# A change to a kernel

A Trainium2 kernel in raw Bass. Each change is traced through the code before it is run; then its result is given, and at the end why.

## The inputs

From the reference program:

~~~python
kernel_name = 'mk_vit_tower_cls_d1_tok_img256_r4_d1f86f'
~~~

The reference program's inputs, by name, type and shape:

~~~text
x: float32 [64, 64, 64, 1]
cls_tok: float32 [1, 1, 64]
L0_tok_p_w: float32 [3, 32]
L0_tok_p_b: float32 [32]
L0_tok_fw1: float32 [4, 32, 32, 12, 12, 2]
L0_tok_fw2: float32 [4, 32, 32, 12, 12, 2]
L0_tok_w_w: float32 [4, 32, 32]
L0_tok_w_b: float32 [4, 32]
L0_tok_bn_g: float32 [4, 32]
L0_tok_bn_b: float32 [4, 32]
L0_tok_q_w: float32 [32, 1]
L0_tok_q_b: float32 [1]
L0_attn_kln_weight: float32 [8, 1, 8]
L0_attn_kln_bias: float32 [8, 1, 8]
L0_attn_vln_weight: float32 [8, 1, 8]
L0_attn_vln_bias: float32 [8, 1, 8]
L0_ffn_router_w: float32 [8, 64]
L0_ffn_w1: float32 [8, 64, 64]
L0_ffn_b1: float32 [8, 64]
L0_ffn_w2: float32 [8, 64, 64]
L0_ffn_b2: float32 [8, 64]
~~~

## The kernel

This version passes the check below. Parts that the changes do not touch are left out, as marked.

~~~python
import numpy as np
import concourse.bass as bass
from concourse import mybir
from contextlib import ExitStack
BATCH, SIDE, CHANNELS, LAYERS = 64, 64, 32, 4
KX_HALF, KY = 12, 12
KX = 2 * KX_HALF
KYH = KY // 2
POSITIONS = SIDE * SIDE
SAMPLES = BATCH * POSITIONS
QUAD = 4
QUADS = BATCH // QUAD
FEATURE_ROWS = 3
FEATURED = 28
PASSES = LAYERS - 1
# ... lines 16 to 18 left out
DIM = HEADS * HEAD_DIM
# ... lines 20 to 31 left out
    for half in range(2):
# ... lines 33 to 37 left out
    for half in range(2):
# ... lines 39 to 65 left out
def shape_tables():
# ... lines 67 to 71 left out
    average = (p[:, None] % 32 == p[None, :] % 32).astype(np.float32) / QUAD
# ... lines 73 to 88 left out
def tower_kernel(nc, images, p_rows, p_cols, mode_w, conv_w, conv_t, layer_cols, q_cols, cls_tok, head_rows,
# ... lines 90 to 104 left out
    with ctx:
        def sem(name):
            return ctx.enter_context(nc.semaphore(name))
        def sems(name, n=2):
            return [sem(f"{name}{i}") for i in range(n)]
# ... lines 110 to 114 left out
        ps = ctx.enter_context(nc.psum_tensor("ps", [128, 8, 512], fp32))
        view = lambda at, n: arena[:, at:at + n]
        A_MODES = 0
        A_RING = A_MODES + BATCH * KY * KX_HALF
        A_OUT = A_RING + HELD * 768
        A_P = A_OUT + 2 * POSITIONS
        A_G = A_P + POSITIONS
# ... lines 122 to 125 left out
        half = lambda tile, h: tile[:, 2048 * h:2048 * h + 2048]
# ... lines 127 to 141 left out
        part = view(A_OUT + POSITIONS, 48 * CHANNELS).rearrange("p (k c) -> p k c", c=CHANNELS)
# ... lines 143 to 153 left out
        stream = [*buf_b, *buf_a, view(A_MODES, POSITIONS), view(A_MODES + POSITIONS, POSITIONS), view(A_P, POSITIONS)]
# ... lines 155 to 166 left out
        ident, average, image_of = masks[:, 0:128], masks[:, 128:256], masks[:, 256:288]
# ... lines 168 to 180 left out
        energy = take(3 * KY + 2)
        sums_oo, sums_ox = energy[:, 0:KY], energy[:, KY:3 * KY]
        lone_energy, other_energy = energy[:, 3 * KY:3 * KY + 1], energy[:, 3 * KY + 1:3 * KY + 2]
        energy_w, weighed = take(3 * KY + 2), take(3 * KY + 2)
# ... lines 185 to 188 left out
        cols2, pair_sums = take(2), take(2)
        (x2_sum, m_sum, w01, zero_sum, r1, r2, r3, mean, var, root, inv, t2, t4, qp, q4, qbias, eps_col,
# ... lines 191 to 194 left out
        expconv = take(FEATURED * CHANNELS)
        mode_q = take(32)
        hrows = take(256)
# ... lines 198 to 204 stand in the diff
        layer_in = sem("layer_in")
        tables_in, late_in, zeroed, grids_in = sem("tables_in"), sem("late_in"), sem("zeroed"), sem("grids_in")
        img_turned, part_full, spect_full = sem("img_turned"), sem("part_full"), sem("spect_full")
# ... lines 208 to 210 left out
        spread_full_0, spread_ev_0 = sem("first_full"), sems("first_ev")
        first_st = sem("first_st")
        feats_zero, f_in = sem("feats_zero"), sems("f_in", FEATS)
        modes_st, last_st, late_st = sems("modes_st"), sem("last_st"), sem("late_st")
        w_in, signed = sems("w_in", KY), sem("signed")
        mix_full, mix_ev, mix_sq = sem("mix_full"), sem("mix_ev"), sem("mix_sq")
# ... lines 217 to 223 stand in the diff
        ld = [sems("ld_a"), sems("ld_b")]
        g_in, g_first = sems("g_in", 3), sems("g_first")
        map_st = sems("map_st")
        turn_done = sem("turn_done")
        a_full, a_free = sems("a_full"), sems("a_free")
# ... lines 229 to 235 left out
        kl_in, xl_full, xl_ev, xl_st, gl_in = sem("kl_in"), sem("xl_full"), sem("xl_ev"), sem("xl_st"), sems("gl_in")
        stream_in, fin_full = sems("stream_in", 7), sem("fin_full")
        bank_full, bank_ev, line_st = sem("bank_full"), sem("bank_ev"), sems("line_st")
# ... lines 239 to 244 left out
        top[0] = A_P
# ... lines 246 to 253 left out
        assert top[0] <= A_P
        h1, n2 = kk, vk
        outt = view(A_P + 4 * COLS, 2048 + 128)
# ... lines 257 to 280 left out
        job_full = sems("job_full")
        job_ev = sems("job_ev")
# ... lines 283 to 289 left out
        stored = sem("stored")
# ... lines 291 to 296 left out
        tok_st = sems("tok_st", len(GROUPS))
# ... lines 298 to 302 left out
        def wait_full(eng, k):
            eng.wait_ge(job_full[k % 2], k // 2 + 1)
        def wait_evacuated(eng, k):
            eng.wait_ge(job_ev[k % 2], k // 2 + 1)
# ... lines 307 to 331 left out
        def sync_tokens(sp):
            o = as_slots(dev)
            for i in range(2):
                sp.wait_ge(out_ready, i + 1)
                for e in range(2):
                    sp.dma_start(out[32 * i + e:32 * i + 32:2, 1:TOKENS, :].rearrange("s t d -> t s d"),
                                 o[64 * e:64 * e + 64, 16 * i:16 * i + 16, :]).then_inc(stored, 16)
            sp.wait_ge(out_ready, 3)
            sp.dma_start(out[:, 0, :], o[0:BATCH, BATCH // 2, :]).then_inc(stored, 16)
            sp.wait_ge(stored, 80)
# ... lines 342 to 353 left out
        def scalar_tokens(act):
            def evac(k, dst, rows, width):
                wait_full(act, k)
                src = ps[0:rows, bank(k):bank(k) + 4, :].rearrange("p b n -> p (b n)")[:, 0:width]
# ... lines 358 to 376 left out
            def gelu(p):
                for i, (at, n) in enumerate(PARTS[0:2]):
                    k = J_UP + 2 * p + i
                    wait_full(act, k)
                    src = ps[:, bank(k):bank(k) + 4, :].rearrange("p b n -> p (b n)")[:, 0:n]
# ... lines 382 to 397 left out
        def tensor_tokens(pe):
# ... lines 399 to 402 left out
            def turn(k, tiles, source, rows):
# ... lines 404 to 601 left out
        def vector_chain(dve, links):
            def link(ins):
                links[0] += 1
                ins.then_inc(vchain, 1)
                dve.wait_ge(vchain, links[0])
# ... lines 607 to 614 left out
            def masked(k, at):
                wait_full(dve, k)
                src = ps[:, bank(k):bank(k) + 2, :].rearrange("p b (i d) -> p (b i) d", d=DIM)
# ... lines 618 to 645 left out
            def rest(i):
                k, (at, n) = (J_N2T, J_N2T2, J_N2C)[i], PARTS[i]
                dve.wait_ge(n2_high, i + 1)
                src = ps[64:128, bank(k):bank(k) + 4, :].rearrange("p b n -> p (b n)")[:, 0:n]
# ... lines 650 to 655 left out
            for whole, high, low in ((w1, w1h, w1l), (router, rth, rtl)):
                nc.vector.tensor_copy(high, whole).then_inc(parted, 1)
                dve.wait_ge(parted, 1 if whole is w1 else 3)
                nc.vector.tensor_tensor(low, whole, high.bitcast(fp32), ALU.subtract).then_inc(parted, 1)
# ... lines 660 to 725 left out
            for p in range(EXPERTS // 2):
                for j, (at, n) in enumerate(SPREAD):
# ... lines 728 to 730 left out
                    src = ps[:, b:b + 2, :].rearrange("p b n -> p (b n)")[:, 0:n]
# ... lines 732 to 781 left out
        def mode_of(l, u):
            return KY * l + u
        GROUPED = 4 * KYH
        def group_of(l, n):
            return GROUPED * l + n
        def first_half(l):
            return ORDER[l][0] // 8
        LAST_SIX = ((KYH - 1, 0), (KYH - 1, 1), (KYH - 2, 2), (KYH - 2, 3), (KYH - 1, 2), (KYH - 1, 3))
        def place_of(n):
            return divmod(n, 4) if n < GROUPED - 6 else LAST_SIX[n - (GROUPED - 6)]
        def turn_of(p, r):
            return GROUPED - 6 + LAST_SIX.index((p, r)) if (p, r) in LAST_SIX else 4 * p + r
# ... lines 794 to 797 left out
        def mix_order(l):
            groups = list(range(GROUPED)) if l < PASSES else []
            steps = []
            for u in range(KY):
                for turn in range(2):
# ... lines 803 to 829 stand in the diff
            return (256 * (2 * l + 2), (512 + 16 * POOLS) * l + 256)[batch % 2]
        def per_map(l):
            return 128 if l < PASSES - 1 else 32
        def stores(l, n):
            return sum(MOVED * per_map(i) for i in range(l)) + n * per_map(l)
# ... lines 835 to 854 stand in the diff
                                  both[64 * t:64 * t + 64, e, 8 * j:8 * j + 8]).then_inc(stored, 16)
        def first_tile(eng, l, p):
            for n in range(2):
                wait_group(eng, l, turn_of(p, n))
            q = ORDER[l][0]
            for t in range(2):
                for e in range(2):
# ... lines 862 to 867 stand in the diff
            shared = batch == LAST and a > 0
            n = 0
            for t in range(2):
                for j in range(2):
                    for r in range(2):
                        for m in range(2):
                            n += 1
                            if shared and n not in (range(3, 17, 3), range(1, 17, 3), range(2, 17, 3))[part]:
                                continue
                            q = min(ORDER[l][4 * batch + a:4 * batch + a + n_quads])
                            src = stage[batch % 2][64 * t + 32 * j:64 * t + 32 * j + 32, q % 4:q % 4 + n_quads]\
# ... lines 879 to 881 left out
                            eng.dma_start(dst, src).then_inc((modes_st[batch % 2], last_st, late_st)[part], 16)
        def last_tile(eng, t):
            for r in range(4):
                eng.dma_start(g_last[64 * t + r:64 * t + 4 * KY:4], line_d[:, t, r]).then_inc(gl_in[t], 16)
        def spectra_placed(eng, l):
            if l == 0:
                eng.wait_ge(modes_st[0], 256)
                eng.wait_ge(first_st, 256)
            else:
                for s in range(2):
                    eng.wait_ge(modes_st[s], (256 * (1 + 2 * l), (512 + 16 * POOLS) * l)[s])
                eng.wait_ge(last_st, 16 * SPS * l)
                eng.wait_ge(late_st, 16 * ACTS * l)
        block = ctx.enter_context(nc.Block())
        @block.sync
        def _(sp):
            for dst, src in ((img[0:BATCH, :], images), (fy.rearrange("p h n -> p (h n)"), fy_d), (fx, fx_d),
                             (masks, masks_d), (p0, p_rows[0:1, :].broadcast_to([128, 32]))):
                sp.dma_start(dst, src).then_inc(tables_in, 16)
            for j in range(QUAD):
# ... lines 902 to 907 left out
            for u in range(FEATS):
                n = min(FEATURED, BATCH - FEATURED * u)
                for r in range(4):
                    quarter = slice(1024 * r, 1024 * r + 1024)
# ... lines 912 to 917 left out
            for j in range(QUAD):
                for r in range(2):
                    for m in range(2):
                        at = 144 * (2 * r + m)
                        dst = modes_run[64 * m + 32 * r:64 * m + 32 * r + 32, 32:64]\
                            .rearrange("p (q j) t n -> p j q (t n)", j=QUAD)[:, j]
                        sp.dma_start(dst, first_stage[1][32 * j:32 * j + 32, :, at:at + 144]).then_inc(first_st, 16)
            def map_store(l, i, h):
                dst = maps_d[l, ORDER[l][i], :, 2048 * h:2048 * h + 2048]
                if l < PASSES - 1:
                    blocks = dst.rearrange("(g c) (j n) -> j c g n", g=4, j=QUAD)
                    for j in range(QUAD):
                        src = half(h_out(l, i), h)[32 * j:32 * j + 32].rearrange("c (g n) -> c g n", g=4)
                        sp.dma_start(blocks[j], src).then_inc(map_st[i % 2], 16)
                else:
                    sp.dma_start(dst, half(h_out(l, i), h)).then_inc(map_st[i % 2], 16)
            def input_load(l, i, h):
                sp.dma_start(half(h_in(l, i), h), maps_d[l - 1, ORDER[l][i], :, 2048 * h:2048 * h + 2048])\
                  .then_inc(ld[i % 2][h], 16)
            def g_load(l, i):
                q = ORDER[l][i]
                for t in range(2):
                    sp.dma_start(gtile[i % 3][64 * t:64 * t + 4 * KY],
                                 half_d[t, q].rearrange("y r g n -> (y r) g n"))\
                      .then_inc(g_in[i % 3], 16)
            def mix(l):
                for p in range(KYH - 2):
                    store_inverse(sp, l, p, 0)
# ... lines 946 to 965 stand in the diff
                            sp.wait_ge(a_free[pair], set_of(l, "out", i, h) + 1)
                        sp.wait_ge(clipped, quad_of(l, i) + 1)
# ... lines 968 to 972 left out
            for l in range(PASSES):
# ... lines 974 to 977 left out
            def stream_load(k):
                sp.dma_start(stream[slot(k)], maps_d[PASSES - 1, CONSUMED[k]]).then_inc(stream_in[slot(k)], 16)
            for s in range(2):
                sp.wait_ge(map_st[s], stores(PASSES, 0))
            for pair in range(2):
                sp.wait_ge(a_full[pair], PER_PASS * PASSES)
            stream_load(2)
            stream_load(3)
            sp.wait_ge(x2_ev, mode_of(LAYERS - 1, 6) + 1)
            stream_load(4)
            sp.wait_ge(x2_full, mode_of(LAYERS - 1, KY - 1) + 1)
# ... lines 989 to 1004 left out
        def _(pool):
# ... lines 1006 to 1015 left out
            for l in range(LAYERS):
                for j in range(QUAD):
                    pool.dma_start(wbd[l][32 * j:32 * j + 32, 32 * j:32 * j + 32], conv_w[l]).then_inc(layer_in, 16)
                if l == 0:
                    for dst, src in ((fyt.rearrange("p h n -> p (h n)"), fyt_d),
                                     (fx2.rearrange("p r n -> p (r n)"), fx2_d), (ix, ix_d), (iy, iy_d),
                                     (qcols, q_cols)):
                        pool.dma_start(dst, src).then_inc(layer_in, 16)
                pool.dma_start(lcols[l], layer_cols[l]).then_inc(layer_in, 16)
            for j in range(QUAD):
# ... lines 1026 to 1032 left out
            for j in range(QUAD):
                for r in range(2):
                    for m in range(2):
                        at = 144 * (2 * r + m)
                        dst = modes_run[64 * m + 32 * r:64 * m + 32 * r + 32, 0:32]\
                            .rearrange("p (q j) t n -> p j q (t n)", j=QUAD)[:, j]
# ... lines 1039 to 1042 left out
            def place(l, batch):
                parts = ((0, 2), (2, 2)) if batch == LAST else ((0, 4),)
                for a, n_quads in parts:
# ... lines 1046 to 1051 stand in the diff
                for ky in range(HELD, KY):
                    weights(l, ky)
                if l < PASSES:
                    pool.wait_ge(mix_full, mode_of(l, 0) + 1)
                    pool.wait_ge(signed, 2 * (KY * l + HELD))
# ... lines 1057 to 1059 left out
                    pool.wait_ge(pads_zero, 2 * l + 2)
                for ky in range(HELD, KY):
                    negate(l, ky)
# ... lines 1063 to 1068 stand in the diff
                    for ky in range(HELD):
                        weights(l + 1, ky)
                    for ky in range(HELD):
# ... lines 1072 to 1104 left out
        def _(act):
# ... lines 1106 to 1110 left out
            for h in range(2):
                act.wait_ge(part_full, h + 1)
                for ri in range(2):
                    src = ps[0:64, 2 * h:2 * h + 2, 0:384].rearrange("p b (c n) -> p n b c", c=4)
                    last = nc.scalar.copy(part[64 * ri:64 * ri + 64, :, 16 * h:16 * h + 16:2]
                                          .rearrange("p k (b c) -> p k b c", c=4), src[:, 48 * ri:48 * ri + 48])
                last.then_inc(part_a, 1)
            by_run = spect.rearrange("p (a t y k) -> p t y a k", a=4, t=2, y=KYH)
            def spect_part(copy, h):
                src = ps[:, 4 + h, 0:288].rearrange("p (y t a k) -> p t y a k", t=2, a=4, k=KX_HALF)
                for t in range(2):
                    last = copy(by_run[:, t, 3 * h:3 * h + 3], src[:, t])
                return last
            act.wait_ge(spect_full, 1)
            spect_part(nc.scalar.copy, 0).then_inc(spect_a, 1)
            def first_evac(copy, q):
                return copy(first_stage[q // 8][:, q % 8].rearrange("p (r n) -> p r n", r=2),
                            ps[:, 4 + 2 * (q % 2):6 + 2 * (q % 2), 0:288])
            for q in range(0, QUADS, 2):
                act.wait_ge(spread_full_0, q + 1)
                first_evac(nc.scalar.copy, q).then_inc(spread_ev_0[0], 1)
            def mixed_target(l, u):
                if l < PASSES:
# ... lines 1134 to 1136 left out
            def mix(l):
                for what, n, part in mix_order(l):
                    if what == "half" and part:
                        i = mode_of(l, n)
                        act.wait_ge(mix_full, i + 1)
                        if n >= 4 and l < PASSES:
                            act.wait_ge(x2_ev, i - 3)
                            act.wait_ge(kx_turned, 2 * (KYH * l + n // 2 - 1))
# ... lines 1145 to 1157 stand in the diff
            def relu(l, q, h):
                if q >= 2:
                    act.wait_ge(map_st[q % 2], stores(l, q // 2))
                    act.wait_ge(h_turned, 2 * quad_of(l, q - 2) + 2)
                for pair in range(2 if h else 1):
                    act.wait_ge(a_full[pair], set_of(l, "out", q, h) + 1)
                    nc.scalar.activation(half(h_out(l, q), h)[:, 1024 * pair:1024 * pair + 1024],
                                         ps[:, 2 * pair:2 * pair + 2, :].rearrange("p b n -> p (b n)"), ACT.Relu,
                                         bias=shift[l], scale=scale[l]).then_inc(a_free[pair], 1)
            def square(l, q, h):
                for pair in range(2 if h else 1):
                    act.wait_ge(a_full[pair], set_of(l, "next", q, h) + 1)
                    src = ps[:, 2 * pair:2 * pair + 2, :]
                    i = 4 * q + 2 * h + pair
                    nc.scalar.activation(src, src, ACT.Square, accum_out=sums_x2[:, i:i + 1])\
                        .then_inc(a_free[pair], 1)
            def modes_evac(l, q, b):
# ... lines 1175 to 1178 left out
                nc.scalar.copy(stage[batch % 2][:, ORDER[l][q] % 4].rearrange("p (a y k) -> p y a k", a=8, y=KYH)
                               [:, 3 * b:3 * b + 3],
                               ps[:, 4 + b, 0:288].rearrange("p (y a k) -> p y a k", y=3, a=8)).then_inc(xs_ev, 1)
            for l in range(PASSES):
                mix(l)
                act.wait_ge(norm_ready, l + 1)
                for q in range(QUADS + 1):
                    if q < QUADS:
                        relu(l, q, 0)
                    if q:
                        square(l, q - 1, 0)
                    if q < QUADS:
                        relu(l, q, 1)
                    if q:
                        modes_evac(l, q - 1, 0)
# ... lines 1194 to 1199 stand in the diff
            nc.scalar.copy(packed[:, 0:2048], ps[:, 4:8, :].rearrange("p b n -> p (b n)")).then_inc(pm_ev, 1)
            act.wait_ge(pm_full, 2)
            nc.scalar.copy(packed[0:64, 2048:2560], ps[0:64, 4, :]).then_inc(pm_ev, 1)
            act.wait_ge(xl_full, 1)
            act.wait_ge(pm_st, 16 * 6)
            nc.scalar.copy(x_last.rearrange("p (b n) -> p b n", b=2), ps[:, 5:7, 0:384]).then_inc(xl_ev, 1)
# ... lines 1206 to 1208 left out
            for g in range(4):
                act.wait_ge(bank_full, g + 1)
                for rows in (slice(0, 32), slice(64, 96)):
# ... lines 1212 to 1222 left out
        def _(pe):
# ... lines 1224 to 1234 left out
            for ky in range(KY):
                last = nc.tensor.matmul(ps[:, 4 + ky // 6, 48 * (ky % 6):48 * (ky % 6) + 48],
                                        part[:, 4 * ky:4 * ky + 4, :].rearrange("p j c -> p (j c)"), fx,
# ... lines 1238 to 1261 left out
            def mode_products(l, u, turn):
                i, s, p, h = mode_of(l, u), u % 2, u // 2, u % 2
                pe.wait_ge(signed, 2 * mode_of(l, 2 * p + 1) + 2)
                if u >= 2:
                    pe.wait_ge(mix_sq, i - 1)
                for k in range(3 * turn, 3 * turn + 3):
                    for e in range(2):
                        for m in range(2):
                            rows = slice(64 * m, 64 * m + 64)
                            last = nc.tensor.matmul(ps[64 * e:64 * e + 64, 2 * s + m, 0:384]
                                                    .rearrange("p (b k) -> p k b", b=BATCH)[:, k],
                                                    ring[2 * p + e][rows, 6 * h + k, :],
# ... lines 1274 to 1289 stand in the diff
                    pe.wait_ge(kx_turned, 2 * (KYH * l + p) + r // 2 + 1)
                if n == 0:
# ... lines 1292 to 1301 stand in the diff
                    rows = slice(64 * e, 64 * e + 64)
                    last = nc.tensor.matmul(ps[:, b + e, :], ix[rows, :], kxin(l, p)[rows, 512 * c:512 * c + 512],
                                            start=True, stop=True)
# ... lines 1305 to 1311 stand in the diff
                    pe.wait_ge(gam_read, 1)
                else:
# ... lines 1314 to 1316 left out
                for what, n, part in mix_order(l):
                    if what == "half":
                        mode_products(l, n, part)
                    elif what == "inverse":
                        inverse(l, n)
                    elif what == "sums":
                        sums(l)
            def free_pair(l, kind, q, h, pair):
# ... lines 1325 to 1333 stand in the diff
                        rows = slice(32 * r, 32 * r + 32)
                        at = 2048 * h + 512 * x
# ... lines 1336 to 1338 left out
            def out_set(l, q, h):
# ... lines 1340 to 1345 left out
                elif l:
# ... lines 1347 to 1351 left out
                else:
                    u, at = QUAD * q // FEATURED, 128 * (q % (FEATURED // QUAD))
                    pe.wait_ge(conv_exp, 1)
                    pe.wait_ge(f_in[u], 16 * 8)
                    for pair in range(2):
                        free_pair(l, "out", q, h, pair)
                        for g in (2 * pair, 2 * pair + 1):
                            rows = slice(32 * g, 32 * g + 32)
                            nc.tensor.matmul(ps[:, g, :], expconv[rows, at:at + 128],
                                             feats[u][rows, 512 * h:512 * h + 512], start=True, stop=False)
                if h == 0 and q == 0:
                    for parity in range(2):
                        pe.wait_ge(g_first[parity], first_written(l, KYH))
                elif h == 0:
                    pe.wait_ge(g_in[s], tile_use(l, q))
                for i, turn in enumerate(TURNS):
                    if i >= 2:
                        pe.wait_ge(turn_done, 2 * (2 * quad_of(l, q) + h) + i - 1)
                    for n in range(2):
                        for half_x, b in turn:
                            rows = slice(64 * half_x, 64 * half_x + 48)
# ... lines 1373 to 1380 left out
            def y_transform(l, q, yh):
# ... lines 1382 to 1389 left out
                for x in range(4):
                    for r in range(4):
                        rows = slice(32 * r, 32 * r + 32)
                        here = turned[rows, 2048 * yh:2048 * yh + 2048]
                        src = here.rearrange("p (h g n) -> p g h n", h=2, g=4)[:, x]
# ... lines 1395 to 1441 left out
            def last_inverse(c):
                for i, turn in enumerate(TURNS):
                    if i >= 2:
                        pe.wait_ge(turn_done, 4 * QUADS * PASSES + 2 * c + i - 1)
# ... lines 1446 to 1485 left out
        def _(dve):
            links = [0]
            def link(ins):
                links[0] += 1
                ins.then_inc(vchain, 1)
                dve.wait_ge(vchain, links[0])
            tt, ts, stt = nc.vector.tensor_tensor, nc.vector.tensor_scalar, nc.vector.scalar_tensor_tensor
# ... lines 1493 to 1517 left out
            for h in range(2):
                dve.wait_ge(part_full, h + 1)
                for ri in range(2):
                    src = ps[64:128, 2 * h:2 * h + 2, 0:384].rearrange("p b (c n) -> p n b c", c=4)
# ... lines 1522 to 1528 left out
            src = ps[:, 5, 0:288].rearrange("p (y t a k) -> p t y a k", t=2, a=4, k=KX_HALF)
# ... lines 1530 to 1569 left out
            def of_mode(l, u):
                if l < PASSES:
                    return mixed(l, u // 2).rearrange("p (b x) -> p b x", b=BATCH)[:, :, 0:KX]\
                        .rearrange("p b (m h k) -> p h m b k", m=2, h=2)[:, u % 2]
                return last_modes[:, u // 2].rearrange("p (m h k b) -> p h m b k", m=2, h=2, b=BATCH)[:, u % 2]
            def scratch(l):
                tile = spectra if l < PASSES else turned
                return (tile[:, at:at + 768].rearrange("p (m b k) -> p m b k", m=2, b=BATCH) for at in (0, 768))
            def pairs_of(l, u, o):
                own, held = scratch(l)
                link(ttr(out=held[0:64, 0], in0=o[0:64, 0], in1=o[0:64, 1], scale=1.0, scalar=0.0, op0=ALU.mult,
                         op1=ALU.add, accum_out=pair_sums[0:64, u:u + 1]))
            def mode_sums(l, u):
                i = mode_of(l, u)
                o = of_mode(l, u)
                b = skip_bank(l, u)
                dve.wait_ge(mix_ev, i + 1)
                dve.wait_ge(x2_full, i + 1)
# ... lines 1588 to 1600 left out
            def first_sums(l):
# ... lines 1602 to 1606 left out
                link(tt(cols2[:, 1:2], m_sum, real, ALU.mult))
                link(ts(t2, m_sum, 1.0 / BATCH, None, ALU.mult))
                link(ts(junk_row, first_row, t2, None, ALU.subtract))
                link(ttr(out=first_row, in0=junk_row, in1=junk_row, scale=1.0, scalar=0.0, op0=ALU.mult, op1=ALU.add,
                         accum_out=zero_sum))
            def squares_of_first(l):
                own, held = scratch(l)
                pairs_of(l, 0, own)
                link(ttr(out=held, in0=own, in1=own, scale=1.0, scalar=0.0, op0=ALU.mult, op1=ALU.add,
                         accum_out=sums_oo[:, 0:1]))
            def turn_kx(l, p):
                if p == 0:
                    dve.wait_ge(pads_zero, 2 * l + 2)
# ... lines 1620 to 1625 stand in the diff
                src = mixed(l, p).rearrange("p (b x) -> p b x", b=BATCH)[:, 32 * j:32 * j + 32]
                dst = kxin(l, p)[:, 1024 * j:1024 * j + 1024].rearrange("p (b o) -> p b o", o=32)
                nc.vector.transpose(dst, src).then_inc(kx_turned, 1)
            def early_sums(l):
                dve.wait_ge(mix_sq, mode_of(l, 1) + 1)
# ... lines 1631 to 1648 left out
            def norm_sums(l):
                dve.wait_ge(mix_sq, mode_of(l, KY - 1) + 1)
                dve.wait_ge(x2_ev, mode_of(l, KY - 1) + 1)
                ttr(out=weighed, in0=energy, in1=energy_w, scale=1.0, scalar=0.0, op0=ALU.mult, op1=ALU.add,
# ... lines 1653 to 1660 stand in the diff
            def norm(l):
                dve.wait_ge(root_ready, l + 1)
                link(nc.vector.reciprocal(inv, root))
                link(tt(scale[l], inv, lcols[l][:, 1:2], ALU.mult))
                link(stt(out=shift[l], in0=scale[l], scalar=t2, in1=lcols[l][:, 2:3], op0=ALU.mult, op1=ALU.add))
# ... lines 1666 to 1680 stand in the diff
                            turn_kx(l, n // 2)
                        if n == 2:
                            first_sums(l)
                        if n == 4:
# ... lines 1685 to 1694 stand in the diff
                        norm(l)
            def relu(l, q):
                if q >= 2:
                    dve.wait_ge(map_st[q % 2], stores(l, q // 2))
                dst = half(h_out(l, q), 0)[:, 1024:2048]
                dve.wait_ge(a_full[1], set_of(l, "out", q, 0) + 1)
                ts(dst, ps[:, 2:4, :].rearrange("p b n -> p (b n)"), scale[l], shift[l], ALU.mult, ALU.add)\
                    .then_inc(a_free[1], 1)
                dve.wait_ge(a_free[1], set_of(l, "out", q, 0) + 1)
                ts(dst, dst, 0.0, None, ALU.max).then_inc(clipped, 1)
            def square(l, q):
# ... lines 1706 to 1709 left out
            def turn_map(l, q, h):
                n = quad_of(l, q)
                for pair in range(2):
                    dve.wait_ge(a_free[pair], set_of(l, "out", q, h) + 1)
                dve.wait_ge(clipped, n + 1)
# ... lines 1715 to 1722 stand in the diff
            def turn_spectra(l, q):
                n = quad_of(l, q)
                dve.wait_ge(y_full, n + 1)
# ... lines 1726 to 1733 stand in the diff
                    nc.vector.transpose(dst, src).then_inc(y_turned, 1)
            for l in range(PASSES):
                mix(l)
                for q in range(QUADS + 1):
                    if q < QUADS:
                        relu(l, q)
                    if q:
                        square(l, q - 1)
# ... lines 1742 to 1747 left out
            ts(q4, qcols[:, 0:1], 1.0 / QUAD, None, ALU.mult).then_inc(q_ready, 1)
            link(ts(mode_q[:, 4:32], image_of[:, 4:32], qp, None, ALU.mult))
            ts(mode_q[:, 0:4].rearrange("p (r e) -> p e r", r=2), image_of[:, 0:4].rearrange("p (e r) -> p e r", e=2), qp,
# ... lines 1751 to 1756 left out
            ts(placed[:, 60:64], image_of[:, 0:4], f1, None, ALU.mult).then_inc(z_ready, 1)
# ... lines 1758 to 1762 left out
def laid_out(x, cls_tok, L0_tok_p_w, L0_tok_p_b, L0_tok_fw1, L0_tok_fw2, L0_tok_w_w, L0_tok_w_b, L0_tok_bn_g,
# ... lines 1764 to 1770 left out
    mode_w = np.stack([f, f[:, :, :, :, :, ::-1]], axis=3).reshape(LAYERS, KY, 128, KX_HALF * 64)
    cols = np.stack([a(L0_tok_w_b), a(L0_tok_bn_g), a(L0_tok_bn_b)], axis=2)
    layer_cols = np.tile(cols, (1, QUAD, 1))
    q_cols = np.stack([np.tile(a(L0_tok_q_w)[:, 0], QUAD), np.tile(a(L0_tok_q_b), 128)], axis=1)
# ... lines 1775 to 1800 left out
~~~

## The check

Each version is built for the chip and then run in the instruction-level simulator with its race detector on. The run must end, and the outputs must be finite and agree with the reference within bounds. A version can fail by a data race, a semaphore race, a deadlock, NaN or inf, wrong values, a read of memory that it has not written, or a refusal by the build. The simulator fills memory that was never written with NaN and refuses most reads of bytes that still belong to an earlier tile.

## Change 1, to the kernel above

~~~diff
--- before.py
+++ after.py
@@ -198,7 +198,7 @@
         stats = take(12 * QUADS)
         gtile = [t.rearrange("p (x n) -> p x n", x=16) for t in (take(2048), *xhalf[0:2])]
         x_pair = [view(at, 4096).rearrange("p (e n) -> p e n", e=2)
-                  for at in (A_G, A_P, A_G, A_P, A_G + 2048, A_P)]
+                  for at in (A_G, A_P, A_G, A_P, A_G + 2048, A_MODES)]
         SCRATCH = top[0]
         top[0] += 4 * SLOTS + 3 * SLOTS * HEADS
         assert top[0] <= ARENA, top[0]
@@ -217,7 +217,7 @@
         x2_full, x2_ev = sem("x2_full"), sem("x2_ev")
         kx_turned, pads_zero = sem("kx_turned"), sem("pads_zero")
         ix_full, ix_ev, ix_st = sem("ix_full"), sems("ix_ev"), sems("ix_st", 4)
-        late_half = sem("late_half")
+        late_half, last_half = sems("late_half"), sem("last_half")
         cols_ready, cols_full, var_ready, root_ready = (sem("cols_ready"), sem("cols_full"), sem("var_ready"),
                                                         sem("root_ready"))
         norm_ready = sem("norm_ready")
@@ -803,27 +803,32 @@
                     steps.append(("half", u, turn))
                     if 2 * u + turn >= AHEAD and groups:
                         steps.append(("inverse", groups.pop(0), 0))
+                    if turn and u < KY - 1:
+                        steps += [("square", u, 0), ("cross", u, 0)]
             tail = [("inverse", n, 0) for n in groups]
-            return steps + tail[0:1] + [("sums", 0, 0)] + tail[1:2] + [("root", 0, 0)] + tail[2:3] + [("norm", 0, 0)] + tail[3:]
+            last = [("cross", KY - 1, 0), *tail[0:2], ("square", KY - 1, 0), *tail[2:3], ("sums", 0, 0), *tail[3:4],
+                    ("root", 0, 0), *tail[4:5], ("norm", 0, 0), *tail[5:6]]
+            return steps + last
         LAST_GROUPS = GROUPED - AHEAD
-        LAST_BANKS = (6, 4, 2, 6, 4, 6)
-        LAST_BEFORE = (17, None, None, 18, 19, 21)
-        LAST_BY = (0, 0, 1, 0, 1, 0)
+        LAST_BANKS = (0, 6, 4, 0, 6, 4)
+        LAST_BEFORE = (None, 17, None, 18, 19, 20)
+        LAST_BY = (0, 0, 1, 0, 0, 1)
         def inverse_bank(n):
             return 6 if n < LAST_GROUPS else LAST_BANKS[n - LAST_GROUPS]
-        def evac_by(n):
-            return LAST_BY[n - LAST_GROUPS] if n >= LAST_GROUPS else 0 if n % 2 else 1
-        def evac_of(l, n):
-            who = evac_by(n)
-            whole = sum(evac_by(i) == who for i in range(GROUPED))
-            return who, whole * l + sum(evac_by(i) == who for i in range(n + 1))
+        def shared(n):
+            return n < LAST_GROUPS - 1 and n % 2 == 1
+        def copied_by(n, who):
+            return shared(n) or who == (LAST_BY[n - LAST_GROUPS] if n >= LAST_GROUPS else 0)
+        def copies(l, n, who):
+            return sum(copied_by(i, who) for i in range(GROUPED)) * l + sum(copied_by(i, who) for i in range(n + 1))
         def wait_group(eng, l, n):
-            who, count = evac_of(l, n)
-            eng.wait_ge(ix_ev[who], count)
+            for who in range(2):
+                if copied_by(n, who):
+                    eng.wait_ge(ix_ev[who], copies(l, n, who))
         def skip_bank(l, u):
             return 6 if u == 1 or (l == PASSES and u % 2) else 4
         def half_stored(l, p, i):
-            return 64 * ((KYH // 2 - (p % 2 and i)) * l + p // 2)
+            return 64 * ((KYH // 2 - (p % 2 or i)) * l + p // 2)
         def first_written(l, p):
             return 64 * (KYH // 2 * l + p // 2)
         def staged(l, batch):
@@ -835,20 +840,21 @@
         def loads(l, n):
             return 16 * (MOVED * (l - 1) + n)
         TURNS = (((0, 0), (1, 1)), ((0, 2), (1, 3)), ((0, 1), (1, 0)), ((0, 3), (1, 2)))
-        def inverse_evac(copy, l, n):
+        def inverse_evac(copy, l, n, banks):
             b, c, p = inverse_bank(n), chunk(l, n), place_of(n)[0]
-            return copy(x_pair[p][:, :, 512 * c:512 * c + 512], ps[:, b:b + 2, :])
+            return copy(x_pair[p][:, banks, 512 * c:512 * c + 512], ps[:, b + banks.start:b + banks.stop, :])
         def staging_free(eng, l, n):
             p, r = place_of(n)
-            eng.wait_ge(ix_st[2 * (p % 2) + r // 2], half_stored(l, p, r // 2))
-            if p >= 2:
+            if p < KYH - 1:
+                eng.wait_ge(ix_st[2 * (p % 2) + r // 2], half_stored(l, p, r // 2))
+            if 2 <= p < KYH - 1:
                 eng.wait_ge(g_first[p % 2], first_written(l, p))
         def store_inverse(eng, l, p, i):
             for n in range(2):
                 wait_group(eng, l, turn_of(p, 2 * i + n))
             j = (i + first_half(l)) % 2
             both = x_pair[p].rearrange("p e (q n) -> p e q n", n=128)
-            stored = late_half if (p, i) == (KYH - 1, 1) else ix_st[2 * (p % 2) + i]
+            stored = late_half[p % 2] if p >= KYH - 2 and i else last_half if p == KYH - 1 else ix_st[2 * (p % 2) + i]
             for e in range(2):
                 for t in range(2):
                     eng.dma_start(half_d[t, 8 * j:8 * j + 8, 2 * p + e].rearrange("q r g n -> (r g) q n"),
@@ -862,6 +868,11 @@
                     row = 64 * t + 4 * (2 * p + e)
                     eng.dma_start(gtile[0][row:row + 4].rearrange("r g n -> r (g n)").rearrange("r (g n) -> r g n", g=16),
                                   x_pair[p][64 * t:64 * t + 64, e, 128 * q:128 * q + 128]).then_inc(g_first[p % 2], 16)
+        def last_pair_gone(eng, l):
+            eng.wait_ge(last_half, 64 * (l + 1))
+            for late in late_half:
+                eng.wait_ge(late, 64 * (l + 1))
+            eng.wait_ge(g_first[1], first_written(l, KYH + 1))
         LAST = QUADS // 4 - 1
         SPS, ACTS, POOLS = 6, 5, 5
         def place_part(eng, l, batch, a, n_quads, part):
@@ -946,20 +957,21 @@
                     store_inverse(sp, l, p, 1)
                 store_inverse(sp, l, KYH - 2, 0)
                 store_inverse(sp, l, KYH - 1, 0)
-                store_inverse(sp, l, KYH - 2, 1)
-                sp.wait_ge(ix_st[0], half_stored(l, KYH, 0))
-                sp.wait_ge(ix_st[2], half_stored(l, KYH + 1, 0))
                 sp.wait_ge(ix_st[1], half_stored(l, KYH - 2, 1))
                 sp.wait_ge(g_first[0], first_written(l, KYH - 2))
+                sp.wait_ge(ix_st[0], half_stored(l, KYH, 0))
+                sp.wait_ge(ix_st[2], half_stored(l, KYH - 1, 0))
+                sp.wait_ge(last_half, 64 * (l + 1))
                 g_load(l, 1)
-                sp.wait_ge(ix_st[1], half_stored(l, KYH, 1))
+                sp.wait_ge(late_half[0], 64 * (l + 1))
                 sp.wait_ge(g_first[0], first_written(l, KYH))
                 g_load(l, 2)
             def layer_pass(l):
                 for s in range(2):
                     sp.wait_ge(map_st[s], stores(l, 0))
-                sp.wait_ge(ix_st[2], half_stored(l, KYH + 1, 0))
-                sp.wait_ge(late_half, 64 * (l + 1))
+                sp.wait_ge(ix_st[3], half_stored(l, KYH - 1, 1))
+                for late in late_half:
+                    sp.wait_ge(late, 64 * (l + 1))
                 for i in range(QUADS - KEPT):
                     for h in range(2):
                         for pair in range(2):
@@ -1046,6 +1058,7 @@
                     pool.wait_ge(xs_ev, 2 * quad_of(l, 4 * batch + a + n_quads - 1) + 2)
                     if batch == 0:
                         pool.wait_ge(x2_full, mode_of(l, KY - 1) + 1)
+                        last_pair_gone(pool, l)
                     place_part(pool, l, batch, a, n_quads, 0)
             for l in range(LAYERS):
                 spectra_placed(pool, l)
@@ -1063,6 +1076,8 @@
                 if l < PASSES:
                     for p in range(KYH):
                         first_tile(pool, l, p)
+                    pool.wait_ge(last_half, 64 * (l + 1))
+                    store_inverse(pool, l, KYH - 2, 1)
                     store_inverse(pool, l, KYH - 1, 1)
                 if l + 1 < LAYERS:
                     pool.wait_ge(xs_ev, 2 * quad_of(l, 0) + 2)
@@ -1145,13 +1160,16 @@
                         src = ps[:, 2 * (n % 2):2 * (n % 2) + 2, 0:384]
                         nc.scalar.copy(mixed_target(l, n), src.rearrange("p m (b k) -> p m b k", b=BATCH))\
                             .then_inc(mix_ev, 1)
+                    elif what == "square":
+                        i = mode_of(l, n)
+                        src = ps[:, 2 * (n % 2):2 * (n % 2) + 2, 0:384]
                         act.wait_ge(mix_ev, i + 1)
                         nc.scalar.activation(src, src, ACT.Square, accum_out=sums_oo[:, n:n + 1] if n else unused)\
                             .then_inc(mix_sq, 1)
-                    elif what == "inverse" and evac_of(l, n)[0] == 0:
+                    elif what == "inverse" and copied_by(n, 0):
                         act.wait_ge(ix_full, group_of(l, n) + 1)
                         staging_free(act, l, n)
-                        inverse_evac(nc.scalar.copy, l, n).then_inc(ix_ev[0], 1)
+                        inverse_evac(nc.scalar.copy, l, n, slice(0, 1 if shared(n) else 2)).then_inc(ix_ev[0], 1)
                     elif what == "root":
                         act.wait_ge(var_ready, l + 1)
                         nc.scalar.activation(root, var, ACT.Sqrt, bias=eps_col).then_inc(root_ready, 1)
@@ -1194,6 +1212,7 @@
                         square(l, q - 1, 1)
                         modes_evac(l, q - 1, 1)
                 act.wait_ge(xs_ev, 2 * QUADS * (l + 1))
+                last_pair_gone(act, l)
                 place_part(act, l, LAST, 2, 2, 2)
             mix(LAYERS - 1)
             act.wait_ge(pm_full, 1)
@@ -1274,16 +1293,17 @@
                                                     modes[rows, :, e, p, 6 * h + k], start=True, stop=True)
                 if turn:
                     last.then_inc(mix_full, 1)
-                elif i:
+                    skip_products(l, u)
+            def skip_products(l, u):
+                i, p, h = mode_of(l, u), u // 2, u % 2
+                if i:
                     pe.wait_ge(x2_ev, i - 1 if u in (1, 2) or l == PASSES else i)
-                for m in range(2):
-                    e = (turn + m) % 2
+                for m, e in ((0, 0), (1, 1), (0, 1), (1, 0)):
                     rows = slice(64 * m, 64 * m + 64)
                     last = nc.tensor.matmul(ps[64 * e:64 * e + 64, skip_bank(l, u) + m, 0:384],
                                             wbd[l][rows, 64 * m:64 * m + 64], modes[rows, :, e, p, 6 * h:6 * h + 6],
                                             start=True, stop=True)
-                if turn:
-                    last.then_inc(x2_full, 1)
+                last.then_inc(x2_full, 1)
             def inverse(l, n):
                 (p, r), b, c = place_of(n), inverse_bank(n), chunk(l, n)
                 if n % 2 == 0:
@@ -1292,10 +1312,10 @@
                     pe.wait_ge(x2_ev, mode_of(l, 1) + 1)
                 elif n < LAST_GROUPS:
                     wait_group(pe, l, n - 1)
-                elif n == LAST_GROUPS + 1:
+                elif n == LAST_GROUPS:
+                    pe.wait_ge(mix_sq, mode_of(l, KY - 2) + 1)
+                elif n == LAST_GROUPS + 2:
                     pe.wait_ge(x2_ev, mode_of(l, KY - 1) + 1)
-                elif n == LAST_GROUPS + 2:
-                    pe.wait_ge(mix_sq, mode_of(l, KY - 1) + 1)
                 else:
                     wait_group(pe, l, LAST_BEFORE[n - LAST_GROUPS])
                 for e in range(2):
@@ -1305,7 +1325,7 @@
                 last.then_inc(ix_full, 1)
             def sums(l):
                 pe.wait_ge(cols_ready, l + 1)
-                nc.tensor.matmul(ps[:, 0, 0:2], average, cols2, start=True, stop=True).then_inc(cols_full, 1)
+                nc.tensor.matmul(ps[:, 2, 0:2], average, cols2, start=True, stop=True).then_inc(cols_full, 1)
             def mix(l):
                 spectra_placed(pe, l)
                 if l == 0:
@@ -1325,9 +1345,9 @@
                 if SETS[kind, q, h]:
                     pe.wait_ge(a_free[pair], set_of(l, kind, q, h))
                 elif pair == 0:
+                    wait_group(pe, l, LAST_GROUPS + 3)
+                else:
                     pe.wait_ge(var_ready, l + 1)
-                else:
-                    wait_group(pe, l, LAST_GROUPS + 2)
             def blocks32(w, source, h, pair, last_one):
                 for x in range(4):
                     for r in (2 * pair, 2 * pair + 1):
@@ -1620,6 +1640,8 @@
                 if p >= 2:
                     dve.wait_ge(ix_full, group_of(l, 4 * (p - 1)))
                 turn_half(l, p, 0)
+                if p == 0:
+                    pairs_of(l, 1, of_mode(l, 1))
                 turn_half(l, p, 1)
             def turn_half(l, p, i):
                 j = (i + first_half(l)) % 2
@@ -1653,8 +1675,8 @@
                     accum_out=cols2[:, 0:1]).then_inc(cols_ready, 1)
             def spread_of(l):
                 dve.wait_ge(cols_full, l + 1)
-                link(ts(mean, ps[:, 0, 1:2], float(QUAD) / SAMPLES, None, ALU.mult))
-                link(ts(t2, ps[:, 0, 0:1], float(QUAD) / SAMPLES, None, ALU.mult))
+                link(ts(mean, ps[:, 2, 1:2], float(QUAD) / SAMPLES, None, ALU.mult))
+                link(ts(t2, ps[:, 2, 0:1], float(QUAD) / SAMPLES, None, ALU.mult))
                 ts(var, t2, 0.0, None, ALU.max).then_inc(var_ready, 1)
                 link(tt(t4, mean, lcols[l][:, 0:1], ALU.add))
                 link(tt(t2, lcols[l][:, 0:1], t4, ALU.subtract))
@@ -1666,15 +1688,15 @@
                 dve.sem_inc(norm_ready, 1)
             def mix(l):
                 for what, n, part in mix_order(l):
-                    if what == "half" and part:
+                    if what == "cross":
+                        if n == KY - 1 and l < PASSES:
+                            dve.wait_ge(ix_full, group_of(l, 4 * (KYH - 2)))
+                            dve.wait_ge(mix_ev, mode_of(l, n) + 1)
+                            turn_half(l, KYH - 1, 0)
                         mode_sums(l, n)
-                        if n == 1:
+                        if n == 1 and l == PASSES:
                             pairs_of(l, 1, of_mode(l, 1))
                         if n == KY - 1:
-                            if l < PASSES:
-                                dve.wait_ge(ix_full, group_of(l, 4 * (KYH - 2)))
-                                turn_half(l, KYH - 1, 0)
-                            norm_sums(l)
                             if l < PASSES:
                                 turn_half(l, KYH - 1, 1)
                         elif n % 2 and l < PASSES:
@@ -1685,10 +1707,12 @@
                             squares_of_first(l)
                         if n == 6:
                             early_sums(l)
-                    elif what == "inverse" and evac_of(l, n)[0] == 1:
+                    elif what == "inverse" and copied_by(n, 1):
                         dve.wait_ge(ix_full, group_of(l, n) + 1)
                         staging_free(dve, l, n)
-                        inverse_evac(nc.vector.tensor_copy, l, n).then_inc(ix_ev[1], 1)
+                        inverse_evac(nc.vector.tensor_copy, l, n, slice(1 if shared(n) else 0, 2)).then_inc(ix_ev[1], 1)
+                    elif what == "sums":
+                        norm_sums(l)
                     elif what == "root":
                         spread_of(l)
                     elif what == "norm":
@@ -1715,8 +1739,9 @@
                 if n:
                     dve.wait_ge(y_full, n)
                 if q == 0 and h == 0:
-                    dve.wait_ge(ix_st[2], half_stored(l, KYH + 1, 0))
-                    dve.wait_ge(late_half, 64 * (l + 1))
+                    for i in range(2):
+                        dve.wait_ge(ix_st[2 + i], half_stored(l, KYH - 1, i))
+                    dve.wait_ge(g_first[1], first_written(l, KYH + 1))
                 src = half(h_out(l, q), h).rearrange("p (b u y) -> p b u y", u=2, y=32)
                 dst = turned.rearrange("p (u h b c) -> p h b u c", u=2, h=2, c=32)[:, h]
                 nc.vector.transpose(dst, src).then_inc(h_turned, 1)
@@ -1726,8 +1751,8 @@
                 if n:
                     dve.wait_ge(xs_full, 2 * n)
                 if q == 0:
-                    for i in range(2):
-                        dve.wait_ge(ix_st[i], half_stored(l, KYH, i))
+                    dve.wait_ge(ix_st[0], half_stored(l, KYH, 0))
+                    dve.wait_ge(late_half[0], 64 * (l + 1))
                 for e in range(2):
                     src = ps[:, 4 + e:8:2, :].rearrange("p s (x c) -> p c x s", c=32)
                     dst = spectra.rearrange("p (k e c) -> p e c k", e=2, c=32)[:, e]
~~~

### Trace

1. Hunks in order:
 - `x_pair[5]` moves from A_P to A_MODES.
 - `late_half` becomes two semaphores, and `last_half` is new.
 - `mix_order` gains "square" and "cross" steps and a new tail.
 - LAST_BANKS, LAST_BEFORE and LAST_BY change. `evac_of` becomes `shared`/`copied_by`/`copies`, and `half_stored` changes.
 - `inverse_evac` takes a bank slice, and `staging_free` skips p=5.
 - `store_inverse` picks its semaphore anew, and `last_pair_gone` is new.
 - SP's mix and layer_pass waits change. Pool takes store (4,1), and pool and act wait on `last_pair_gone`.
 - ACT splits out "square". PE groups all skip products after turn 1, changes the inverse waits, moves sums to bank 2 and swaps the free_pair waits.
 - DVE moves `pairs_of(l,1)`, reorders cross/sums, reads bank 2, and changes the first-quad waits of turn_map and turn_spectra.

2. Schedule. Six LAST entries give AHEAD=6 and LAST_GROUPS=18. Pops occur at 2u+turn = 6..23, so groups 0..17 go out in the loop and the tail holds 18..23. The tail runs: cross 11, inv 18, inv 19, square 11, inv 20, sums, inv 21, root, inv 22, norm, inv 23. For l=PASSES the tail slices are empty and cross, square, sums, root and norm remain.

3. Copy counts. Odd n from 1 to 15 are shared. ACT copies 0..17, 18, 19, 21 and 22, which is 22 per pass. DVE copies eight shared halves plus 20 and 23, which is 10. Each engine meets them in ascending n, so `copies(l, n, who)` is exact. A shared copy gives ACT bank 6 and DVE bank 7, [128,1,512] each, so the two never share a bank. The next inverse waits on both engines through `wait_group`.

4. Tail banks.
 - Group 18 writes 0-1 after `mix_sq` ≥ 12l+11, so square 10 on banks 0-1 is done.
 - Group 19 writes 6-7 after 17. Group 20 writes 4-5 after `x2_ev` of mode 11.
 - Groups 21, 22 and 23 follow 18, 19 and 20 on the same banks.
 - Sums writes bank 2 after `cols_ready`, which `norm_sums` raises only after `mix_sq` of mode 11 (banks 2-3).
 - `out` pair 0 waits for group 21, and pair 1 waits for `var_ready`, after both DVE reads of bank 2.
 
 Every bank has its release.

5. Could y_transform overwrite banks 4-7 before 22 and 23 are copied, now that turn_map no longer waits for `late_half`? Group 22 is copied on ACT before relu(0,0), whose `a_free` turn_map awaits. Group 23 is copied on DVE ahead of turn_map. The Trainium skill gives both queues as strict FIFO, and `h_turned` follows both.

6. Store counters. ix_st[0] takes p=0,2,4, 3 per pass. ix_st[1] takes (0,1) and (2,1); ix_st[2] takes (1,0) and (3,0); ix_st[3] takes (1,1) and (3,1), 2 per pass. `3-(p%2 or i)` gives 3,2,2,2. Four DMAs of 16 make 64 per store. `half_stored(l,5,i)` is 64(2l+2), the full count for the odd ones. `last_half` and each late half get 64 per pass. All match.

7. Is x_pair[5] written while modes are still read? It covers the first 4096 of 9216 mode columns. Group 18 is issued after skip_products(11), and the Trainium skill states that matmuls start and complete in program order, so `ix_full` for 18 implies that the mode reads are over. The next writers are the place_part calls. Pool and ACT call `last_pair_gone`: last_half, both late halves, and g_first[1] ≥ 64(3l+3). SP waits last_half in mix and both late halves in layer_pass. Its later placements follow PE's q=0 wait for `g_first` on both parities, with the same 3l+3 count. Closed for each writer.

8. Without staging waits for p=5, first_tile(3) and first_tile(5) can be in flight together on g_first[1]. The waits on it are 64(3l+1), first made by p=3 staging before tile 3 is issued, and the full 64(3l+3). No wait sits between, so mixed increments cannot pass one early.

9. g_load(1) and g_load(2). Reads of half_d for first-half quads need every i=0 store: ix_st[0] full, ix_st[2] full, and `last_half`. All are waited. The tile overwrite keeps ix_st[1] ≥ 64(2l+2) with g_first[0], and the second load waits for late_half[0] and full g_first[0].

10. Deadlock search. skip(u) waits for cross u-1, which follows shared copy n=2(u-1)-5, already issued on PE before half(u,0). ACT's square u follows copy 2u-5, also issued earlier. turn_half(5,0) waits for `ix_full` 24l+16, groups 0..15; group 18 then waits for kx_turned from it. DVE copy 20 precedes norm_sums, and PE 20 precedes sums. Root waits for var_ready, which needs square 11, queued ahead of it on ACT. Pool waits for last_half only after all first tiles, and SP's (5,0) needs groups 18 and 19 alone. No cycle.

11. Skip products. The pairs (0,0),(1,1),(0,1),(1,0) equal the old two turns. Mode 2 waits x2_ev ≥ i-1, so mode 0 is out of bank 4; from mode 3, ≥ i for l < PASSES. x2_full rises once, on the last matmul. Fine.

12. The removed early wait also lost an ordering: mix_full(u) used to imply x2_ev of mode u-1. Does ACT's mode-4 copy now overtake a reader of mixed(0)? ACT still waits x2_ev ≥ i-3 and kx_turned ≥ 2(6l+1). pairs_of(1) sits between the two turn_half calls, linked, so kx_turned covers it. first_sums at cross 2 is not covered by those waits. Its operand definitions are left out; squares_of_first takes mode 0 from scratch `own`, which suggests a kept copy. This stays the one open point.

13. turn_map's target needs pairs 1 and 3 gone: ix_st[2], ix_st[3] and g_first[1] are waited. turn_spectra keeps ix_st[0] full and late_half[0] for pair 4.

14. Weighing: counts, banks and cycles close on printed lines. The riskiest new access is ACT's copy of group 18 into A_MODES, closed by PE order with `ix_full` on one side and `last_pair_gone` on the other. The remaining doubt is first_sums against the mode-4 copy, which would be a data race. A pass is forecast.

Verdict before the run: it passes the check (chance of passing: 71 in 100).

### Result

The version passed the check. It also gave the right result on a Trainium2 chip.

## Why change 1 passed

A near version failed with a semaphore race:

~~~text
SemaphoreRace: DVE (I-14455) waits for semaphore $157 ix_st2 >= 128, which can be met by SP (I-153) (incremented it to 80), SP (I-154) (incremented it to 96), SP (I-155) (incremented it to 112), SP (I-156) (incremented it to 128) and also by SP (I-172) (incremented it to 144), SP (I-173) (incremented it to 160), SP (I-174) (incremented it to 176), SP (I-175) (incremented it to 192): on hardware the wait may pass after either.
~~~

From that version to this one:

~~~diff
--- before.py
+++ after.py
@@ -218,5 +218,5 @@
         kx_turned, pads_zero = sem("kx_turned"), sem("pads_zero")
         ix_full, ix_ev, ix_st = sem("ix_full"), sems("ix_ev"), sems("ix_st", 4)
-        late_half = sems("late_half")
+        late_half, last_half = sems("late_half"), sem("last_half")
         cols_ready, cols_full, var_ready, root_ready = (sem("cols_ready"), sem("cols_full"), sem("var_ready"),
                                                         sem("root_ready"))
@@ -829,5 +829,5 @@
             return 6 if u == 1 or (l == PASSES and u % 2) else 4
         def half_stored(l, p, i):
-            return 64 * ((KYH // 2 - i) * l + p // 2)
+            return 64 * ((KYH // 2 - (p % 2 or i)) * l + p // 2)
         def first_written(l, p):
             return 64 * (KYH // 2 * l + p // 2)
@@ -855,5 +855,5 @@
             j = (i + first_half(l)) % 2
             both = x_pair[p].rearrange("p e (q n) -> p e q n", n=128)
-            stored = late_half[p % 2] if p >= KYH - 2 and i else ix_st[2 * (p % 2) + i]
+            stored = late_half[p % 2] if p >= KYH - 2 and i else last_half if p == KYH - 1 else ix_st[2 * (p % 2) + i]
             for e in range(2):
                 for t in range(2):
@@ -870,5 +870,5 @@
                                   x_pair[p][64 * t:64 * t + 64, e, 128 * q:128 * q + 128]).then_inc(g_first[p % 2], 16)
         def last_pair_gone(eng, l):
-            eng.wait_ge(ix_st[2], half_stored(l, KYH + 1, 0))
+            eng.wait_ge(last_half, 64 * (l + 1))
             for late in late_half:
                 eng.wait_ge(late, 64 * (l + 1))
@@ -961,5 +961,6 @@
                 sp.wait_ge(g_first[0], first_written(l, KYH - 2))
                 sp.wait_ge(ix_st[0], half_stored(l, KYH, 0))
-                sp.wait_ge(ix_st[2], half_stored(l, KYH + 1, 0))
+                sp.wait_ge(ix_st[2], half_stored(l, KYH - 1, 0))
+                sp.wait_ge(last_half, 64 * (l + 1))
                 g_load(l, 1)
                 sp.wait_ge(late_half[0], 64 * (l + 1))
@@ -969,5 +970,4 @@
                 for s in range(2):
                     sp.wait_ge(map_st[s], stores(l, 0))
-                sp.wait_ge(ix_st[2], half_stored(l, KYH + 1, 0))
                 sp.wait_ge(ix_st[3], half_stored(l, KYH - 1, 1))
                 for late in late_half:
@@ -1077,5 +1077,5 @@
                     for p in range(KYH):
                         first_tile(pool, l, p)
-                    pool.wait_ge(ix_st[2], half_stored(l, KYH + 1, 0))
+                    pool.wait_ge(last_half, 64 * (l + 1))
                     store_inverse(pool, l, KYH - 2, 1)
                     store_inverse(pool, l, KYH - 1, 1)
@@ -1742,5 +1742,5 @@
                     for i in range(2):
                         dve.wait_ge(ix_st[2 + i], half_stored(l, KYH - 1, i))
-                    dve.wait_ge(g_first[1], first_written(l, KYH - 1))
+                    dve.wait_ge(g_first[1], first_written(l, KYH + 1))
                 src = half(h_out(l, q), h).rearrange("p (b u y) -> p b u y", u=2, y=32)
                 dst = turned.rearrange("p (u h b c) -> p h b u c", u=2, h=2, c=32)[:, h]
~~~

The place where it could most easily have broken is the semaphore for the store of half 0 of pair 5. `staging_free` no longer waits for that pair ("if p < KYH - 1:"), because `x_pair` now puts it at `A_MODES`. Nothing then holds its store back until the store of (3,0) has landed.

The near version counted both on `ix_st[2]`. At l=0, (1,0) brings it to 64, (3,0) to 128 and (5,0) to 192. `turn_map` waits for `half_stored(l, KYH - 1, 0)`, which is 128. The message says SP I-153 to I-156 (80 to 128) and SP I-172 to I-175 (144 to 192) can both meet it. Each group is four steps of 16, likely (3,0) and (5,0).

The rule comes from the message, and the Trainium skill's DMA page agrees: two DMAs in flight on one semaphore can fill a count before the earlier has landed.

This version gives (5,0) its own semaphore: "else last_half if p == KYH - 1". `half_stored` then counts two stores per pass on `ix_st[2]`, so 128 is its full count in pass 0. The `g_first[1]` wait also rises from 64(3l+2) to the full 64(3l+3), since tiles 3 and 5 can overlap.

The trace in hindsight. The forecast was right. Step 8 decided it for `g_first[1]`: tiles 3 and 5 overlap, and the only waits are 64(3l+1), first made before tile 3, and the full 64(3l+3). Step 6 has the right totals (3, 2, 2, 2 stores per pass, 64 per store) but does not ask whether another store could meet the 64(2l+2) wait on `ix_st[2]`; that separation is what the near version lacked. The pass settles, for the checker, the doubt of step 12 about `first_sums` against the mode-4 copy, whose operands are left out. Step 13 rested on left-out placements of `turned` and `spectra`, and step 9 on those of `xhalf`.

To carry over. When a change drops the wait that kept one DMA store behind an earlier one, list every wait on the semaphore they share; a wait for less than the full count can then be met by the later store, even if all totals agree, unless that store is ordered after the wait or after the increments that the wait counts.
